# Rebalancing of the first-phase operand splits between Pool and DVE, with a reordering of the opening PE, DVE and Pool programs

A Trainium2 kernel in raw Bass, reviewed for correctness before it was run.

## The reference

~~~python
import numpy as np
import jax
import jax.numpy as jnp
def _softmax(x, axis=-1):
    return jax.nn.softmax(x, axis=axis)
def _gelu(x):
    return jax.nn.gelu(x, approximate=True)
def _silu(x):
    return jax.nn.silu(x)
def _sigmoid(x):
    return jax.nn.sigmoid(x)
def _layernorm(x, axis=-1, eps=1e-05):
    m = jnp.mean(x, axis=axis, keepdims=True)
    v = jnp.var(x, axis=axis, keepdims=True)
    return (x - m) / jnp.sqrt(v + eps)
def _scatter_add(tgt, idx, src, axis=0):
    return tgt.at[idx].add(src)
def _segment_sum(src, seg, n):
    return jax.ops.segment_sum(src, seg, n)
kernel_name = 'mk_xattn_ffn_d1_seqx_r8_f614dd'
def setup_inputs(seed: int=0):
    np.random.seed(seed)
    _w = jnp.asarray
    def _rec_inputs():
        import jax
        import jax.numpy as jnp
        _rk = jax.random.key(seed)
        x = -0.0003929 + 0.9999 * jax.random.normal(jax.random.fold_in(_rk, 1), (16, 64, 512), jnp.float32)
        _lenS = 64 - jax.random.randint(jax.random.fold_in(_rk, 7), (16,), 0, max(1, 64 // 4) + 1, jnp.int32)
        _lenS2 = 64 - jax.random.randint(jax.random.fold_in(_rk, 8), (16,), 0, max(1, 64 // 4) + 1, jnp.int32)
        _ctx_4096P = jax.random.normal(jax.random.fold_in(_rk, 11), (16, 16, 512), jnp.float32)
        _ctx_4096c = jax.random.dirichlet(jax.random.fold_in(_rk, 511), 0.3 * jnp.ones((16,), jnp.float32), (16, 64))
        _ctx_4096t = jnp.einsum('bsk,bkd->bsd', _ctx_4096c, _ctx_4096P)
        _ctx_4096t = _ctx_4096t * jax.lax.rsqrt(jnp.mean(jnp.square(_ctx_4096t)) + 1e-12) * 0.953939
        ctx_4096 = 2.81802e-05 + 1.00001 * (_ctx_4096t + 0.3 * jax.random.normal(jax.random.fold_in(_rk, 611), (16, 64, 512), jnp.float32))
        itok_BxS2_0_2047 = jax.random.randint(jax.random.fold_in(_rk, 12), (16, 64), 0, 256, jnp.int32)
        return (x, ctx_4096, itok_BxS2_0_2047)
    x, ctx_4096, itok_BxS2_0_2047 = _rec_inputs()
    def _L0_xattn_setup():
        import jax, jax.numpy as jnp
        import numpy as np
        HIDDEN = 512
        N_HEADS = 32
        N_KV_HEADS = 8
        HEAD_DIM = HIDDEN // N_HEADS
        N_REP = N_HEADS // N_KV_HEADS
        ROPE_THETA = 10000.0
        B, S = (2, 256)
        def _rotate_half(x):
            x1, x2 = jnp.split(x, 2, axis=-1)
            return jnp.concatenate((-x2, x1), axis=-1)
        def _rope_cos_sin(position_ids):
            inv_freq = 1.0 / ROPE_THETA ** (jnp.arange(0, HEAD_DIM, 2, dtype=jnp.float32) / HEAD_DIM)
            freqs = position_ids[..., None].astype(jnp.float32) * inv_freq
            emb = jnp.concatenate((freqs, freqs), axis=-1)
            return (jnp.cos(emb)[:, None, :, :], jnp.sin(emb)[:, None, :, :])
        key = jax.random.key(seed)
        ks = jax.random.split(key, 9)
        sc = 1.0 / np.sqrt(HIDDEN)
        query = jax.random.normal(ks[0], (B, S, HIDDEN), jnp.float32)
        key_t = jax.random.normal(ks[1], (B, S, HIDDEN), jnp.float32)
        value = jax.random.normal(ks[2], (B, S, HIDDEN), jnp.float32)
        position_ids = jnp.sort(jax.random.randint(ks[3], (B, S), 0, S), axis=-1)
        Wq = jax.random.normal(ks[4], (HIDDEN, N_HEADS * HEAD_DIM), jnp.float32) * sc
        Wk = jax.random.normal(ks[5], (HIDDEN, N_KV_HEADS * HEAD_DIM), jnp.float32) * sc
        Wv = jax.random.normal(ks[6], (HIDDEN, N_KV_HEADS * HEAD_DIM), jnp.float32) * sc
        Wo = jax.random.normal(ks[7], (N_HEADS * HEAD_DIM, HIDDEN), jnp.float32) * sc
        return {'query': query, 'key': key_t, 'value': value, 'position_ids': position_ids, 'Wq': Wq, 'Wk': Wk, 'Wv': Wv, 'Wo': Wo}
    _L0_xattn_all = _L0_xattn_setup()
    _L0_xattn_in = {k: v for k, v in _L0_xattn_all.items() if k in ('Wq', 'Wk', 'Wv', 'Wo')}
    del _L0_xattn_all
    def _L0_ffn_setup():
        import jax, jax.numpy as jnp
        import numpy as np
        IN_F = 512
        OUT_F = 512
        RANK = 8
        NUM_EXPERTS = 64
        TOP_K = 16
        ROUTER_DIM = 16
        ALPHA = 32
        SCALING = ALPHA / TOP_K
        BOTTLENECK = NUM_EXPERTS * RANK
        key = jax.random.key(seed)
        ks = jax.random.split(key, 5)
        x = jax.random.normal(ks[0], (4, 512, IN_F), dtype=jnp.float32)
        bound_a = float(np.sqrt(6.0 / IN_F))
        A_w = jax.random.uniform(ks[1], (BOTTLENECK, IN_F), jnp.float32, -bound_a, bound_a)
        B_w = jax.random.normal(ks[2], (OUT_F, BOTTLENECK), dtype=jnp.float32) * 0.02
        Wq_w = jax.random.normal(ks[3], (ROUTER_DIM, IN_F), dtype=jnp.float32) * 0.02
        keys = jax.random.normal(ks[4], (NUM_EXPERTS, ROUTER_DIM), dtype=jnp.float32) * 0.01
        return {'x': x, 'A_w': A_w, 'B_w': B_w, 'Wq_w': Wq_w, 'keys': keys}
    _L0_ffn_all = _L0_ffn_setup()
    _L0_ffn_in = {k: v for k, v in _L0_ffn_all.items() if k in ('A_w', 'B_w', 'Wq_w', 'keys')}
    del _L0_ffn_all
    return {'x': x, 'ctx_4096': ctx_4096, 'itok_BxS2_0_2047': itok_BxS2_0_2047, 'L0_xattn_Wq': _L0_xattn_in['Wq'], 'L0_xattn_Wk': _L0_xattn_in['Wk'], 'L0_xattn_Wv': _L0_xattn_in['Wv'], 'L0_xattn_Wo': _L0_xattn_in['Wo'], 'L0_ffn_A_w': _L0_ffn_in['A_w'], 'L0_ffn_B_w': _L0_ffn_in['B_w'], 'L0_ffn_Wq_w': _L0_ffn_in['Wq_w'], 'L0_ffn_keys': _L0_ffn_in['keys']}
def reference(x, ctx_4096, itok_BxS2_0_2047, L0_xattn_Wq, L0_xattn_Wk, L0_xattn_Wv, L0_xattn_Wo, L0_ffn_A_w, L0_ffn_B_w, L0_ffn_Wq_w, L0_ffn_keys):
    import jax
    import jax.numpy as jnp
    def _L0_xattn_ref(query, key, value, position_ids, Wq, Wk, Wv, Wo):
        import jax, jax.numpy as jnp
        import numpy as np
        HIDDEN = 512
        N_HEADS = 32
        N_KV_HEADS = 8
        HEAD_DIM = HIDDEN // N_HEADS
        N_REP = N_HEADS // N_KV_HEADS
        ROPE_THETA = 10000.0
        B, S = (2, 256)
        def _rotate_half(x):
            x1, x2 = jnp.split(x, 2, axis=-1)
            return jnp.concatenate((-x2, x1), axis=-1)
        def _rope_cos_sin(position_ids):
            inv_freq = 1.0 / ROPE_THETA ** (jnp.arange(0, HEAD_DIM, 2, dtype=jnp.float32) / HEAD_DIM)
            freqs = position_ids[..., None].astype(jnp.float32) * inv_freq
            emb = jnp.concatenate((freqs, freqs), axis=-1)
            return (jnp.cos(emb)[:, None, :, :], jnp.sin(emb)[:, None, :, :])
        nb, q_len, _ = query.shape
        q = jnp.einsum('bse,ef->bsf', query, Wq).reshape(nb, q_len, N_HEADS, HEAD_DIM).transpose(0, 2, 1, 3)
        k = jnp.einsum('bse,ef->bsf', key, Wk).reshape(nb, q_len, N_KV_HEADS, HEAD_DIM).transpose(0, 2, 1, 3)
        v = jnp.einsum('bse,ef->bsf', value, Wv).reshape(nb, q_len, N_KV_HEADS, HEAD_DIM).transpose(0, 2, 1, 3)
        cos, sin = _rope_cos_sin(position_ids)
        q = q * cos + _rotate_half(q) * sin
        k = k * cos + _rotate_half(k) * sin
        k = jnp.repeat(k, N_REP, axis=1)
        v = jnp.repeat(v, N_REP, axis=1)
        scale = 1.0 / jnp.sqrt(jnp.asarray(HEAD_DIM, q.dtype))
        scores = jnp.einsum('bhqd,bhkd->bhqk', q, k) * scale
        probs = jax.nn.softmax(scores, axis=-1)
        ctx = jnp.einsum('bhqk,bhkd->bhqd', probs, v)
        ctx = ctx.transpose(0, 2, 1, 3).reshape(nb, q_len, N_HEADS * HEAD_DIM)
        return jnp.einsum('bsf,fe->bse', ctx, Wo)
    def _L0_ffn_ref(x, A_w, B_w, Wq_w, keys):
        import jax, jax.numpy as jnp
        import numpy as np
        IN_F = 512
        OUT_F = 512
        RANK = 8
        NUM_EXPERTS = 64
        TOP_K = 16
        ROUTER_DIM = 16
        ALPHA = 32
        SCALING = ALPHA / TOP_K
        BOTTLENECK = NUM_EXPERTS * RANK
        q = jnp.einsum('bsd,rd->bsr', x, Wq_w)
        scores = jnp.einsum('bsr,er->bse', q, keys)
        top_vals, top_idx = jax.lax.top_k(scores, TOP_K)
        top_w = jax.nn.softmax(top_vals, axis=-1)
        gate = jnp.sum(jax.nn.one_hot(top_idx, NUM_EXPERTS, dtype=top_w.dtype) * top_w[..., None], axis=-2)
        z = jnp.einsum('bsd,nd->bsn', x, A_w)
        z = z.reshape(*z.shape[:-1], NUM_EXPERTS, RANK)
        z_gated = (z * gate[..., None]).reshape(*z.shape[:-2], BOTTLENECK)
        out = jnp.einsum('bsn,on->bso', z_gated, B_w) * SCALING
        return out
    x = x + _L0_xattn_ref(_layernorm(x, axis=-1), ctx_4096, ctx_4096, itok_BxS2_0_2047, L0_xattn_Wq, L0_xattn_Wk, L0_xattn_Wv, L0_xattn_Wo)
    x = x + _L0_ffn_ref(_layernorm(x, axis=-1), L0_ffn_A_w, L0_ffn_B_w, L0_ffn_Wq_w, L0_ffn_keys)
    return x
_drawn_inputs = setup_inputs
def setup_inputs(seed=0):
    import zlib
    import numpy as np
    out = dict(_drawn_inputs(seed))
    spreads = {}
    factors = {}
    for name, (base, spread) in spreads.items():
        noise = np.random.default_rng([zlib.crc32(name.encode()), seed]).standard_normal(out[name].shape)
        drawn = base * np.exp(spread * noise) if base else spread * noise
        out[name] = jnp.asarray(drawn.astype(out[name].dtype))
    for name, factor in factors.items():
        out[name] = (out[name] * factor).astype(out[name].dtype)
    return out
~~~

## The kernel before

This version passed the check below.

Parts that the change does not touch are left out, as marked.

~~~python
import numpy as np
import concourse.bass as bass
from concourse import mybir
from contextlib import ExitStack
F32 = mybir.dt.float32
F32R = mybir.dt.float32r
I32 = mybir.dt.int32
ALU = mybir.AluOpType
ACT = mybir.ActivationFunctionType
AX = mybir.AxisListType
P = 128
BATCH = 64
D = 512
DK = D // P
HD = 16
KVH = 8
REP = 4
RAW = 2
RAW_Q = 1
FIRST = 3
DIRECT = 4
XN = 6
PAIRS = KVH // 2
HALF_H = KVH // 2
ROWS = P // 2
QUAD = P // 4
KV = KVH * HD
E = 64
RANK = 8
TOP = 16
ROUTER = 16
AM = E + D
HALF = AM // 2
Z0 = HALF - E
TOKENS = 1024
T = TOKENS // P
J = HD // 2
EPS = 1e-5
SCALE = float(HD) ** -0.5
GATE_SCALE = 32 / TOP
STEPS = 12
WARM = 9
TAKEN = -3.0e38
MAGIC = 1.5 * 2.0 ** 23
TWO_PI = 2 * np.pi
PI_A = float(np.round(TWO_PI * 2 ** 8) / 2 ** 8)
PI_B = float(np.round((TWO_PI - PI_A) * 2 ** 20) / 2 ** 20)
PI_C = float(np.float32(TWO_PI - PI_A - PI_B))
PI_LOW = float(np.nextafter(np.float32(np.pi), np.float32(0)))
def build(nc, x, xT, cT, pos, wq, wqT, wkv, wo, aT, router, bT, out):
    ctx = ExitStack()
    with ctx:
        def sb(name, shape, dt=F32):
            return ctx.enter_context(nc.sbuf_tensor(name, shape, dt))
        def pb(name, shape):
            return ctx.enter_context(nc.psum_tensor(name, shape, F32))
        def sem(name):
            return ctx.enter_context(nc.semaphore(name))
        x_sb = sb("x_sb", [P, XN, D])
        cT_in = sb("cT_in", [P, 2, DK, P])
        wq_sb = sb("wq_sb", [P, DK, D])
        wkv_sb = sb("wkv_sb", [P, DK, 2 * KV])
        pos_sb = sb("pos_sb", [P, T], I32)
        wq_hi, wq_lo = sb("wq_hi", [P, DK, D], F32R), sb("wq_lo", [P, DK, D], F32R)
        wkv_hi, wkv_lo = sb("wkv_hi", [P, DK, 2 * KV], F32R), sb("wkv_lo", [P, DK, 2 * KV], F32R)
        wo_hi, wo_lo = sb("wo_hi", [P, REP, D], F32R), sb("wo_lo", [P, REP, D], F32R)
        am_hi, am_lo = sb("am_hi", [P, DK, AM], F32R), sb("am_lo", [P, DK, AM], F32R)
# ... lines 68 to 126 left out
        ps_w0, ps_w1 = pb("ps_w0", [P, D]), pb("ps_w1", [P, D])
        ps_t0, ps_t1 = pb("ps_t0", [P, D]), pb("ps_t1", [P, D])
        k_a = ps_w1[:, 2 * KV:3 * KV]
        ps_o = ps_s[:, 0:2, :]
        ROUTE = ps_s[:, :, 0:E]
        def z_bank(t, half):
            if t == T - 1:
                return ps_s[:, half, 0:HALF]
            if half == 0 or t < T - 4:
                return ps_w1[:, 0:HALF]
            return ps_w0[:, 0:HALF] if t == T - 4 else ps_s[:, 3, 0:HALF]
        def x2_of(t):
            return (x2[:, 0, :], x2[:, 1, :], wq_sb[:, 0, :])[t % 3]
        SUMS = ps_t1[:]
        def wqT_of(k):
            return (xT_raw[:].rearrange("p k q -> p (k q)"), res[:], z_sb, zg)[k]
        def inv_of(t):
            return ps_s[:, 0, 0:2 * HD].rearrange("p (h u) -> p h u", h=2) if t < T - 2 else inv_late[:]
        def x2T_of(t):
            return (x2T_hi, x2T_lo) if t < T - 1 else (xT_hi, xT_lo)
        def zT_of(t):
            return (xT_hi, xT_lo) if t == T - 2 else (zT_hi, zT_lo)
        def x2T_bank(t):
            return ps_t0 if t == T - 1 else ps_t1
        def y_bank(t):
            return ps_w1[:] if t < T - 1 else ps_s[:, 2, :]
        def xhT_bank(t):
            return ps_t1 if t == 1 or t > FIRST else ps_t0
        def kT_bank(t):
            return (ps_t1 if t < FIRST else ps_t0)[:, 0:P]
        def mT_bank(t):
            return ps_s[:, 3, 0:2 * P]
        def up_of(t):
            return (ps_w0 if t < T - 2 else ps_w1)[:]
        def up_bank(half):
            return (ps_w0, ps_t0)[half][:, 0:D // 2]
        ld_pos, ld_router, ld_wo, ld_am, ld_b = (sem("ld_" + n) for n in ("pos", "router", "wo", "am", "b"))
        ld_x = [sem(f"ld_x{t}") for t in range(T)]
        ld_c = [sem(f"ld_c{t}") for t in range(T)]
        ld_wq = [sem(f"ld_wq{k}") for k in range(DK)]
        ld_xT = {t: sem(f"ld_xT{t}") for t in range(DIRECT, T)}
        ld_wkv = [sem(f"ld_wkv{half}") for half in range(2)]
        wq_sum_ok, sums_ps, sums_ok = (sem(n) for n in ("wq_sum_ok", "sums_ps", "sums_ok"))
        ld_wqT = [sem(f"ld_wqT{k}") for k in range(DK)]
        cs_q_ok, q_mean_ok = sem("cs_q_ok"), sem("q_mean_ok")
        warm_ok, ident_ok, mask_ok, pick_ok = sem("warm_ok"), sem("ident_ok"), sem("mask_ok"), sem("pick_ok")
        sel_ok, const_ok, mask_step = sem("sel_ok"), sem("const_ok"), sem("mask_step")
        v_ones = sem("v_ones")
        rope_step, cs_ok = sem("rope_step"), sem("cs_ok")
        wq_h, wq_l, wkv_h, wkv_l = sem("wq_h"), sem("wq_l"), sem("wkv_h"), sem("wkv_l")
        wo_h, wo_l, am_h, am_l, b_h, b_l = (sem(n) for n in ("wo_h", "wo_l", "am_h", "am_l", "b_h", "b_l"))
        route_ps, route_ok = sem("route_ps"), sem("route_ok")
        stat1, rstd1_ok, shift1_ok = sem("stat1"), sem("rstd1_ok"), sem("shift1_ok")
        xh_ok, xhT_ps = sem("xh_ok"), sem("xhT_ps")
        x_raw_ok, x_hi_ok, x_lo_ok = sem("x_raw_ok"), sem("x_hi_ok"), sem("x_lo_ok")
        c_hi_ok, c_lo_ok = sem("c_hi_ok"), sem("c_lo_ok")
        kv_ps, q_ps = sem("kv_ps"), sem("q_ps")
        k_rot, v_st_ok = sem("k_rot"), sem("v_st_ok")
        q_rot, q_r_ok = sem("q_rot"), sem("q_r_ok")
        kT_ps, kT_hi_ok, kT_lo_ok = sem("kT_ps"), sem("kT_hi_ok"), sem("kT_lo_ok")
        qT_ps, qT_hi_ok, qT_lo_ok = sem("qT_ps"), sem("qT_hi_ok"), sem("qT_lo_ok")
        k_bd_ok, v_bd_ok = sem("k_bd_ok"), sem("v_bd_ok")
        s_ps, max_ok, m_hi_ok, m_lo_ok = sem("s_ps"), sem("max_ok"), sem("m_hi_ok"), sem("m_lo_ok")
        m_ps, mT_ok, sT_ps, exp_ok = sem("m_ps"), sem("mT_ok"), sem("sT_ps"), sem("exp_ok")
        o_ps, o_step, o_ok = sem("o_ps"), sem("o_step"), sem("o_ok")
        oT_hi_ok, oT_lo_ok = sem("oT_hi_ok"), sem("oT_lo_ok")
        y_ps, x2_ok, mean2_ok, x2_c_ok = sem("y_ps"), sem("x2_ok"), sem("mean2_ok"), sem("x2_c_ok")
        stat2, rstd2_ok = sem("stat2"), sem("rstd2_ok")
        x2T_ps, x2T_hi_ok, x2T_lo_ok = sem("x2T_ps"), sem("x2T_hi_ok"), sem("x2T_lo_ok")
        z_ps, s_ok, z_ok = sem("z_ps"), sem("s_ok"), sem("z_ok")
        top_step, e_ok, zg_ok = sem("top_step"), sem("e_ok"), sem("zg_ok")
        zT_ps, zT_hi_ok, zT_lo_ok = sem("zT_ps"), sem("zT_hi_ok"), sem("zT_lo_ok")
        up_ps, res_ok, stored = sem("up_ps"), sem("res_ok"), sem("stored")
        block = ctx.enter_context(nc.Block())
        @block.sync
        def _(sp):
            def load_x(t):
                if t >= XN:
                    sp.wait_ge(x2_ok, t - XN + 1)
                sp.dma_start(x_sb[:, t % XN, :], x[t]).then_inc(ld_x[t], 16)
            def load_xT(t):
                if t == DIRECT:
                    sp.wait_ge(wq_sum_ok, 1)
                else:
                    sp.wait_ge(x_lo_ok, t - RAW_Q)
                sp.dma_start(xT_raw[:], xT[t]).then_inc(ld_xT[t], 16)
            def load_wqT(k):
                if k == 0:
                    sp.wait_ge(q_ps, RAW)
                elif k == 2:
                    sp.wait_ge(wo_l, REP)
                sp.dma_start(wqT_of(k), wqT[:, k, :]).then_inc(ld_wqT[k], 16)
            def load_c(t):
                if t >= 2:
                    sp.wait_ge(kv_ps, t - 1)
                sp.dma_start(cT_in[:, t % 2], cT[t]).then_inc(ld_c[t], 16)
            def store(t):
                sp.wait_ge(res_ok, t + 1)
                sp.dma_start(out[t], res[:]).then_inc(stored, 16)
            load_x(0)
            for half in range(2):
                ks = slice(2 * half, 2 * half + 2)
                sp.dma_start(wkv_sb[:, ks, :], wkv[:, ks, :]).then_inc(ld_wkv[half], 16)
            for k in range(DK):
                sp.dma_start(wq_sb[:, k, :], wq[:, k, :]).then_inc(ld_wq[k], 16)
            load_x(1)
            load_c(1)
# ... lines 234 to 267 left out
        def _(pool):
            def split_lo(lo, raw, hi, high, low, k):
                pool.wait_ge(high, k + 1)
                pool.tensor_tensor(lo[:, k, :], raw[:, k, :], hi[:, k, :].bitcast(F32),
# ... lines 272 to 312 left out
                    .broadcast_to([P, 2, HALF_H, BATCH]),
                    half_mask[:].unsqueeze(1).unsqueeze(3).broadcast_to([P, 2, HALF_H, BATCH]),
                    ALU.mult).then_inc(k_bd_ok, 1)
            def o_low(t):
                pool.wait_ge(oT_hi_ok, t + 1)
                pool.tensor_tensor(oT_lo[:], o_n[:].rearrange("p (b r q) -> p r b q", b=2, r=REP),
                                   oT_hi[:].bitcast(F32), ALU.subtract).then_inc(oT_lo_ok, 1)
            def deviation2(t):
                pool.wait_ge(stat2, 3 * t + 3)
                if t >= 1:
                    pool.wait_ge(top_step, STEPS * t)
                    pool.wait_ge(e_ok, t)
                pool.tensor_tensor(rstd2[:], ve2[:], neg_half[:], ALU.pow).then_inc(rstd2_ok, 1)
            def gated(t):
                pool.wait_ge(top_step, STEPS * t + STEPS)
                pool.wait_ge(z_ok, 2 * t + 2)
                if t >= 1:
                    pool.wait_ge(zT_ps, t)
                pool.tensor_tensor(zg.rearrange("p (e r) -> p e r", r=RANK),
                                   z_sb.rearrange("p (e r) -> p e r", r=RANK),
                                   gate[:].unsqueeze(2).broadcast_to([P, E, RANK]),
                                   ALU.mult).then_inc(zg_ok, 1)
            pool.memset(ident[:], 0.0).then_inc(mask_step, 1)
            pool.memset(head_mask[:], SCALE).then_inc(mask_step, 1)
            for j in range(J):
                f = np.float32(1.0) / np.float32(10000.0) ** np.float32(2 * j / HD)
                pool.memset(freq[:, j:j + 1], float(f)).then_inc(const_ok, 1)
            pool.memset(half_pi[:], float(np.pi / 2)).then_inc(const_ok, 1)
            pool.memset(neg_half[:], -0.5).then_inc(const_ok, 1)
            pool.wait_ge(mask_step, 2)
            pool.affine_select(out=ident[:], in_=ident[:], compare_op=ALU.not_equal, fill=1.0, base=0,
                               pattern=[[-1, P]], channel_multiplier=1).then_inc(ident_ok, 1)
            pool.affine_select(out=head_mask[:], in_=head_mask[:], compare_op=ALU.is_ge, fill=0.0, base=0,
                               pattern=[[-HD, KVH]], channel_multiplier=1).then_inc(mask_step, 1)
            pool.memset(v_bd[:], 1.0).then_inc(v_ones, 1)
            pool.wait_ge(mask_step, 3)
            pool.affine_select(out=head_mask[:], in_=head_mask[:], compare_op=ALU.is_ge, fill=0.0, base=HD - 1,
                               pattern=[[HD, KVH]], channel_multiplier=-1).then_inc(mask_step, 1)
            pool.memset(pick[:], 0.0).then_inc(pick_ok, 1)
            pool.wait_ge(mask_step, 4)
            pool.tensor_tensor(half_mask[:], head_mask[:, 0:HALF_H], head_mask[:, HALF_H:KVH], ALU.add)\
                .then_inc(mask_ok, 1)
            pool.wait_ge(pick_ok, 1)
            pool.affine_select(out=pick[:], in_=pick[:], compare_op=ALU.not_equal, fill=1.0, base=0,
                               pattern=[[-(QUAD + 2), PAIRS], [-2 * KVH, 2], [-KVH, 2], [-1, 2]],
                               channel_multiplier=1).then_inc(pick_ok, 1)
            def first():
                deviation1(0)
                pool.wait_ge(rope_step, 9)
                for k in range(DK):
                    split_lo(wkv_lo, wkv_sb, wkv_hi, wkv_h, wkv_l, k)
                split_lo(wq_lo, wq_sb, wq_hi, wq_h, wq_l, 0)
                deviation1(1)
                split_lo(wq_lo, wq_sb, wq_hi, wq_h, wq_l, 1)
                k_blocks(0, 0)
                k_blocks(0, 1)
                split_lo(wq_lo, wq_sb, wq_hi, wq_h, wq_l, 2)
                split_lo(wq_lo, wq_sb, wq_hi, wq_h, wq_l, 3)
                deviation1(2)
                c_low(2)
                split_lo(wo_lo, wo_sb, wo_hi, wo_h, wo_l, 0)
                k_blocks(1, 0)
                rotated_q(1)
                k_blocks(1, 1)
            def second():
                deviation1(3)
                split_lo(wo_lo, wo_sb, wo_hi, wo_h, wo_l, 1)
                split_lo(wo_lo, wo_sb, wo_hi, wo_h, wo_l, 2)
                split_lo(wo_lo, wo_sb, wo_hi, wo_h, wo_l, 3)
                split_lo(am_lo, am_sb, am_hi, am_h, am_l, 0)
                o_low(0)
                split_lo(am_lo, am_sb, am_hi, am_h, am_l, 1)
                split_lo(am_lo, am_sb, am_hi, am_h, am_l, 2)
                rotated_q(2)
                c_low(3)
                k_blocks(2, 0)
                k_blocks(2, 1)
                split_lo(am_lo, am_sb, am_hi, am_h, am_l, 3)
            def step(i):
                f, n, p = i - 2, i + 1, i + 2
                if p >= DIRECT:
                    deviation1(p)
                if f >= 0:
                    gated(f)
                else:
                    split_lo(b_lo, b_sb, b_hi, b_h, b_l, 0)
                deviation2(i - 1)
                o_low(i)
                k_blocks(p, 0)
                k_blocks(p, 1)
                if p + 1 < T:
                    x_low(p + 1)
                rotated_q(p)
                if p + 1 < T:
                    c_low(p + 1)
                if f < 0:
                    for k in range(1, DK):
                        split_lo(b_lo, b_sb, b_hi, b_h, b_l, k)
            def last():
                l, m, a, z = T - 1, T - 2, T - 3, T - 4
                gated(z)
                deviation2(a)
                o_low(m)
# ... lines 416 to 426 left out
        def _(act):
# ... lines 428 to 550 left out
            def first():
                act.wait_ge(const_ok, J + 1)
                act.activation(preload[:, 0:1], half_pi[:], ACT.Sin)
                for k in range(DK):
                    act.wait_ge(ld_wkv[k // 2], 16)
                    split_hi(wkv_hi, wkv_sb, wkv_h, k)
                x_raw(0)
                act.wait_ge(rope_step, 9)
# ... lines 559 to 563 left out
                for k in range(2):
                    act.wait_ge(ld_wq[k], 16)
                    split_hi(wq_hi, wq_sb, wq_h, k)
                values_out(0)
                act.activation(preload[:, 1:2], half_pi[:], ACT.Exp)
                k_high(0)
                act.wait_ge(ld_wq[2], 16)
                split_hi(wq_hi, wq_sb, wq_h, 2)
                normalise(1)
                act.wait_ge(ld_wq[3], 16)
                split_hi(wq_hi, wq_sb, wq_h, 3)
                x_high(1)
                q_high(0)
# ... lines 577 to 688 left out
        def _(dve):
            def split_lo(lo, raw, hi, high, low, k):
                dve.wait_ge(high, k + 1)
                dve.tensor_tensor(lo[:, k, :], raw[:, k, :], hi[:, k, :].bitcast(F32), ALU.subtract)\
# ... lines 693 to 715 left out
            def rotate_k(t):
# ... lines 717 to 727 left out
                dve.tensor_tensor(k_r[:], k_a, k_b[:], ALU.add).then_inc(k_rot, 1)
            def k_low(t):
                dve.wait_ge(kT_hi_ok, t + 1)
                if t >= 1:
# ... lines 732 to 734 left out
            def rotate_q(t):
                H = REP * KVH
# ... lines 737 to 750 left out
                dve.tensor_tensor(q_b[:].rearrange("p (h s j) -> p h s j", h=H, s=2), w[:, :, ::-1, :],
                                  angles(HD, t, H), ALU.mult).then_inc(q_rot, 1)
            def q_low(t):
                dve.wait_ge(qT_hi_ok, t + 1)
                dve.tensor_tensor(qT_lo[:, t % 2].rearrange("p b r q -> p r b q"),
# ... lines 756 to 879 left out
                dve.tensor_tensor(lo[:], ps_t1[:].rearrange("p (k q) -> p k q", k=DK),
                                  hi[:].bitcast(F32), ALU.subtract).then_inc(zT_lo_ok, 1)
            def result(t):
                dve.wait_ge(up_ps, t + 1)
                if t == 0:
                    dve.wait_ge(wq_sum_ok, 2)
                else:
                    dve.wait_ge(stored, 16 * t)
                dve.tensor_tensor(res[:], up_of(t), x2_of(t), ALU.add).then_inc(res_ok, 1)
            def first():
                dve.memset(warm[:], 0.0).then_inc(warm_ok, 1)
                dve.wait_ge(ld_x[0], 16)
                dve.bn_stats(bn1[:], x_sb[:, 0, :]).then_inc(stat1, 1)
                dve.wait_ge(ld_pos, 16)
                dve.tensor_copy(pos_f[:], pos_sb[:]).then_inc(rope_step, 1)
                dve.wait_ge(stat1, 1)
                dve.bn_aggr(mv1[:], bn1[:]).then_inc(stat1, 1)
                dve.wait_ge(stat1, 2)
                dve.tensor_scalar_add(ve1[:], mv1[:, 1:2], EPS).then_inc(stat1, 1)
                dve.wait_ge(rope_step, 1)
                dve.wait_ge(const_ok, J)
                dve.tensor_tensor(ang[:], pos_f[:].unsqueeze(2).broadcast_to([P, T, J]),
                                  freq[:].unsqueeze(1).broadcast_to([P, T, J]), ALU.mult).then_inc(rope_step, 1)
                dve.wait_ge(rope_step, 2)
                dve.tensor_scalar(turns[:], ang[:], float(1 / TWO_PI), MAGIC, ALU.mult, ALU.add)\
                   .then_inc(rope_step, 1)
                dve.wait_ge(rope_step, 3)
                dve.tensor_scalar(turns[:], turns[:], MAGIC, None, ALU.subtract).then_inc(rope_step, 1)
                dve.wait_ge(rope_step, 4)
                dve.scalar_tensor_tensor(rem[:, 0], turns[:], -PI_A, ang[:], ALU.mult, ALU.add).then_inc(rope_step, 1)
                dve.wait_ge(rstd1_ok, 1)
                dve.tensor_scalar(xh[:], x_sb[:, 0, :], mv1[:, 0:1], rstd1[:], ALU.subtract, ALU.mult)\
                   .then_inc(xh_ok, 1)
                dve.wait_ge(rope_step, 5)
                dve.scalar_tensor_tensor(rem[:, 1], turns[:], -PI_B, rem[:, 0], ALU.mult, ALU.add)\
                   .then_inc(rope_step, 1)
                dve.wait_ge(rope_step, 6)
                dve.scalar_tensor_tensor(rem[:, 2], turns[:], -PI_C, rem[:, 1], ALU.mult, ALU.add)\
                   .then_inc(rope_step, 1)
                dve.wait_ge(rope_step, 7)
                dve.tensor_scalar(rem[:, 2], rem[:, 2], PI_LOW, -PI_LOW, ALU.min, ALU.max).then_inc(rope_step, 1)
                dve.wait_ge(rope_step, 8)
                dve.scalar_tensor_tensor(abs_r[:], rem[:, 2], -1.0, rem[:, 2], ALU.mult, ALU.max)\
                   .then_inc(rope_step, 1)
                dve.wait_ge(pick_ok, 2)
                dve.reduce_sum(pick_sum[:], pick[:].rearrange("p c j b h -> p b h c j"), AX.XY).then_inc(sel_ok, 1)
                dve.wait_ge(sel_ok, 1)
                dve.tensor_copy(sel[:].rearrange("p b (h k) -> p b h k", h=2),
                                pick_sum[:].unsqueeze(3).broadcast_to([P, 2, 2, BATCH])).then_inc(sel_ok, 1)
                dve.wait_ge(cs_ok, 4)
                rotate_k(0)
                statistics1(1)
                k_low(0)
                dve.wait_ge(q_ps, 1)
                H = REP * KVH
                w = ps_w0[:].rearrange("p (h s j) -> p h s j", h=H, s=2)
                dve.tensor_tensor(q_b[:].rearrange("p (h s j) -> p h s j", h=H, s=2), w[:, :, ::-1, :],
                                  table(HD, 0, H), ALU.mult).then_inc(q_rot, 1)
                dve.wait_ge(q_rot, 1)
                dve.tensor_tensor(w, w, table(0, 0, H), ALU.mult).then_inc(q_rot, 1)
                dve.wait_ge(q_rot, 2)
                dve.tensor_tensor(q_r[:].rearrange("p (r k d) -> p k r d", r=REP, k=KVH),
                                  ps_w0[:].rearrange("p (k r d) -> p k r d", r=REP, k=KVH),
                                  q_b[:].rearrange("p (k r d) -> p k r d", r=REP, k=KVH),
                                  ALU.add).then_inc(q_r_ok, 1)
                rotate_k(1)
                x_low(1)
                q_low(0)
                statistics1(2)
                top(0, 0)
                top(0, 1)
                m_parts(0)
                k_low(1)
                rotate_q(1)
                x_low(2)
                statistics1(3)
            def second():
                rotate_k(2)
                q_low(1)
                attend(0)
                top(1, 0)
                top(1, 1)
                m_parts(1)
                k_low(2)
                rotate_q(2)
                x_low(3)
                residual(0)
                statistics2(0)
            def step(i):
                f, g, n, p = i - 2, i - 1, i + 1, i + 2
                if p >= DIRECT:
                    statistics1(p)
                if f >= 0:
                    route(f)
                    x2_low(g)
                attend(i, lambda: q_low(n))
                rotate_k(p)
                top(n, 0)
                if f >= 0:
                    rotate_q(p)
                top(n, 1)
                k_low(p)
                if f < 0:
                    m_parts(n)
                    x2_low(g)
                    rotate_q(p)
                else:
                    m_parts(n)
                    z_low(f)
                residual(i)
                statistics2(i)
                if f >= 0:
                    result(f)
            def last():
                l, m, a, z = T - 1, T - 2, T - 3, T - 4
                def maxima():
                    top(l, 0)
# ... lines 997 to 999 left out
                    route(a)
                route(z, lambda: q_low(l))
                x2_low(a)
                attend(m, maxima)
                result(z)
                attend(l)
                residual(m)
                statistics2(m)
                x2_low(m)
                residual(l)
                x2_centre_last()
                statistics2(l)
                route(m, lambda: x2_low(l))
                z_low(a)
                route(l, lambda: z_low(m))
                gated_last()
                result(a)
                z_low(l)
                result(m)
                result_last()
            first()
            second()
            for i in range(1, T - 2):
                step(i)
            last()
        @block.tensor
        def _(pe):
            def product(dst, hi, lo, w_hi, w_lo, cols, chunks=range(DK)):
                for k in chunks:
                    pe.matmul(dst, hi(k), w_hi[:, k, cols], start=(k == 0), stop=False)
                    pe.matmul(dst, hi(k), w_lo[:, k, cols], start=False, stop=False)
                    mm = pe.matmul(dst, lo(k), w_hi[:, k, cols], start=False, stop=(k == DK - 1))
                return mm
            def high_part(dst, hi, w_hi, w_lo, cols, chunks=range(DK)):
                for k in chunks:
                    pe.matmul(dst, hi(k), w_hi[:, k, cols], start=(k == 0), stop=False)
                    pe.matmul(dst, hi(k), w_lo[:, k, cols], start=False, stop=False)
            def low_part(dst, lo, w_hi, cols, chunks=range(DK)):
                for k in chunks:
                    mm = pe.matmul(dst, lo(k), w_hi[:, k, cols], start=False, stop=(k == DK - 1))
                return mm
            def chunk(t):
                return lambda k: t[:, k, :]
            def turn(dst, src, n):
                for k in range(n):
                    mm = pe.transpose(dst[:, P * k:P * (k + 1)], src[:, P * k:P * (k + 1)], ident[:])
                return mm
            def keep_warm(bank, n):
                for _ in range(n):
                    pe.matmul(bank, warm[:, 0:P], warm[:], start=True, stop=True)
            def turn_xh(t):
                pe.wait_ge(xh_ok, t + 1)
                turn(xhT_bank(t), xh, DK).then_inc(xhT_ps, 1)
            def kv_high(t):
                if t == RAW:
                    pe.wait_ge(wkv_l, DK)
                    pe.wait_ge(v_st_ok, t)
                pe.wait_ge(c_hi_ok, t - RAW + 1)
                high_part(ps_w1[:, 0:2 * KV], chunk(cT_hi), wkv_hi, wkv_lo, slice(0, 2 * KV))
            def kv_low(t):
                pe.wait_ge(c_lo_ok, t - RAW + 1)
                low_part(ps_w1[:, 0:2 * KV], chunk(cT_lo), wkv_hi, slice(0, 2 * KV)).then_inc(kv_ps, 1)
            def project_kv(t):
                kv_high(t)
                kv_low(t)
            def turn_k(t):
                pe.wait_ge(k_rot, 3 * t + 3)
                pe.transpose(kT_bank(t), k_r[:], ident[:]).then_inc(kT_ps, 1)
            def project_q(t, chunks):
                if t == RAW_Q:
                    pe.wait_ge(wq_l, chunks[-1] + 1)
                    pe.wait_ge(q_r_ok, 1)
                pe.wait_ge(x_hi_ok, t - RAW_Q + 1)
                pe.wait_ge(x_lo_ok, t - RAW_Q + 1)
                return product(ps_w0[:], chunk(xT_hi), chunk(xT_lo), wq_hi, wq_lo, slice(0, D), chunks)
            def sum_columns():
                pe.wait_ge(wq_sum_ok, DK)
                for k in range(DK):
                    mm = pe.transpose(SUMS[:, P * k:P * (k + 1)], sums[:, k:k + 1].broadcast_to([P, P]), ident[:])
                mm.then_inc(sums_ps, 1)
            def q_high_part(t, chunks):
                pe.wait_ge(wq_l, chunks[-1] + 1)
                pe.wait_ge(x_hi_ok, t - RAW_Q + 1)
                pe.wait_ge(q_r_ok, 1)
                high_part(ps_w0[:], chunk(xT_hi), wq_hi, wq_lo, slice(0, D), chunks)
            def q_low_part(t, chunks):
                pe.wait_ge(x_lo_ok, t - RAW_Q + 1)
                low_part(ps_w0[:], chunk(xT_lo), wq_hi, slice(0, D), chunks)
            def turn_q(t):
                pe.wait_ge(q_r_ok, t + 1)
                pe.wait_ge(kT_lo_ok, t + 1)
                turn(ps_t0, q_r, REP).then_inc(qT_ps, 1)
            def scores(t, b):
                pe.wait_ge(qT_hi_ok, t + 1)
                pe.wait_ge(qT_lo_ok, t + 1)
                pe.wait_ge(k_bd_ok, 2 * t + 2)
                if t >= 1:
                    if b == 0:
                        pe.wait_ge(exp_ok, 4 * t)
                    else:
                        pe.wait_ge(o_step, 3 * t if t < T - 1 else 3 * t - 2)
                for rp in range(2):
                    for n, (q, k) in enumerate(((qT_hi, k_bd_hi), (qT_hi, k_bd_lo), (qT_lo, k_bd_hi))):
                        for half in range(2):
                            rows = slice(ROWS * half, ROWS * (half + 1))
# ... lines 1105 to 1156 left out
                if t == 1:
                    pe.wait_ge(sums_ok, 1)
                turn(x2T_bank(t), x2_c, DK).then_inc(x2T_ps, 1)
            def down_high(t, half):
                if t == 0:
                    pe.wait_ge(am_l, DK)
                pe.wait_ge(x2T_hi_ok, t + 1)
                high_part(z_bank(t, half), chunk(x2T_of(t)[0]), am_hi, am_lo, slice(HALF * half, HALF * (half + 1)))
            def down_low(t, half):
                pe.wait_ge(x2T_lo_ok, t + 1)
                low_part(z_bank(t, half), chunk(x2T_of(t)[1]), am_hi, slice(HALF * half, HALF * (half + 1)))\
                    .then_inc(z_ps, 1)
            def project_down(t, half):
                down_high(t, half)
                down_low(t, half)
            def turn_zg(t):
                pe.wait_ge(zg_ok, t + 1 if t < T - 1 else T + 1)
                turn(ps_t1, zg, DK).then_inc(zT_ps, 1)
            def up_high(t, chunks=range(DK)):
                if t == 0:
                    pe.wait_ge(b_l, DK)
                pe.wait_ge(zT_hi_ok, t + 1)
                high_part(up_of(t), chunk(zT_of(t)[0]), b_hi, b_lo, slice(0, D), chunks)
            def up_low(t):
                pe.wait_ge(zT_lo_ok, t + 1)
                low_part(up_of(t), chunk(zT_of(t)[1]), b_hi, slice(0, D)).then_inc(up_ps, 1)
            def raw_kv(t, chunks=range(DK)):
                pe.wait_ge(ld_c[t], 16)
                if t >= 1:
                    pe.wait_ge(v_st_ok, t)
                for k in chunks:
                    mm = pe.matmul(ps_w1[:, 0:2 * KV], cT_in[:, t % 2, k, :], wkv_sb[:, k, :],
                                   start=(k == 0), stop=(k == DK - 1))
                return mm
            def raw_q(t, k):
                pe.wait_ge(x_raw_ok, t + 1)
                return pe.matmul(ps_w0[:], xT_raw[:, k, :], wq_sb[:, k, :], start=(k == 0), stop=(k == DK - 1))
            def first():
                pe.wait_ge(warm_ok, 1)
                keep_warm(ps_t1[:], WARM)
                pe.wait_ge(ident_ok, 1)
                pe.wait_ge(ld_wkv[0], 16)
                raw_kv(0, [0, 1])
                turn_xh(0)
                pe.wait_ge(ld_wkv[1], 16)
                raw_kv(0, [2, 3]).then_inc(kv_ps, 1)
                for k in range(DK):
                    pe.wait_ge(ld_wq[k], 16)
                    mm = raw_q(0, k)
                    if k == 2:
                        turn_k(0)
                mm.then_inc(q_ps, 1)
                raw_kv(1).then_inc(kv_ps, 1)
                pe.wait_ge(kT_lo_ok, 1)
                turn_xh(1)
                turn_q(0)
                pe.wait_ge(ld_router, 16)
                for k in range(DK):
                    rows = slice(QUAD * k, QUAD * (k + 1))
                    mm = pe.matmul(ROUTE[:, k, :], router_sb[rows, 0:P], router_sb[rows, P:P + E], start=True, stop=True)
                mm.then_inc(route_ps, 1)
                q_high_part(1, [0, 1])
                pe.wait_ge(route_ok, 1)
                scores(0, 0)
                scores(0, 1)
                turn_k(1)
                q_low_part(1, [0, 1])
                project_q(1, [2, 3]).then_inc(q_ps, 1)
                pe.wait_ge(qT_lo_ok, 1)
                turn_xh(2)
                turn_m(0)
                kv_high(2)
            def second():
                pe.wait_ge(sel_ok, 2)
                turned_scores(0)
                kv_low(2)
                pe.wait_ge(q_rot, 4)
                project_q(2, [0, 1])
                turn_q(1)
                values(0)
                project_q(2, [2])
                turn_k(2)
                project_q(2, [3]).then_inc(q_ps, 1)
                pe.wait_ge(qT_lo_ok, 2)
                turn_xh(3)
                scores(1, 0)
                scores(1, 1)
                pe.wait_ge(v_st_ok, 3)
                out_high(0)
                out_low_part(0, [0, 1])
                turn_m(1)
                out_low_part(0, [2, 3]).then_inc(y_ps, 1)
            def step(i):
                f, g, n, p = i - 2, i - 1, i + 1, i + 2
                turned_scores(i)
                if f >= 0:
                    pe.wait_ge(x2_ok, i)
                    project_down(f, 0)
                    if f >= 1:
                        pe.wait_ge(res_ok, f)
                    else:
                        pe.wait_ge(q_rot, 2 * p)
                    project_q(p, [0, 1])
                    pe.wait_ge(z_ok, 2 * f + 1)
                    project_down(f, 1)
                    turn_x2(g)
                else:
                    pe.wait_ge(q_rot, 2 * p)
                    project_q(p, [0, 1, 2])
                values(i)
                turn_q(n)
                if f < 0:
                    turn_x2(g)
# ... lines 1270 to 1278 left out
                if f >= 0:
                    pe.wait_ge(x2T_lo_ok, i)
                    turn_zg(f)
                    turn_k(p)
                project_q(p, [3]).then_inc(q_ps, 1)
                if f < 0:
                    turn_k(p)
                pe.wait_ge(v_st_ok, p + 1)
                project_out(i)
# ... lines 1288 to 1296 left out
            def last():
# ... lines 1298 to 1300 left out
                project_down(z, 0)
                turn_q(l)
                pe.wait_ge(res_ok, z)
                pe.wait_ge(q_rot, 2 * T)
# ... lines 1305 to 1363 left out
def kernel(x, ctx_4096, itok_BxS2_0_2047, L0_xattn_Wq, L0_xattn_Wk, L0_xattn_Wv, L0_xattn_Wo,
# ... lines 1365 to 1393 left out
    ins = [nc.dram_tensor(n, a.shape, mybir.dt.from_np(a.dtype), kind="ExternalInput").ap()
           for n, a in arrays.items()]
    out = nc.dram_tensor("out", (T, P, D), F32, kind="ExternalOutput").ap()
# ... lines 1397 to 1400 left out
~~~

## The change

The change shortens the start of the kernel. Two of the four low-part splits of the key/value weights move from Pool to DVE under a new semaphore `wkv_l_late`, so Pool reaches the query-weight splits sooner. On PE the first query projection is no longer interrupted by `turn_k(0)`, and the router products fill the wait before `turn_q(0)`. On DVE `k_low(0)` moves behind the first query product, and `q_low(0)` is issued ahead of `x_low(1)` so that the first scores can start earlier.

~~~diff
--- before.py
+++ after.py
@@ -172,9 +172,9 @@
         warm_ok, ident_ok, mask_ok, pick_ok = sem("warm_ok"), sem("ident_ok"), sem("mask_ok"), sem("pick_ok")
         sel_ok, const_ok, mask_step = sem("sel_ok"), sem("const_ok"), sem("mask_step")
         v_ones = sem("v_ones")
         rope_step, cs_ok = sem("rope_step"), sem("cs_ok")
-        wq_h, wq_l, wkv_h, wkv_l = sem("wq_h"), sem("wq_l"), sem("wkv_h"), sem("wkv_l")
+        wq_h, wq_l, wkv_h, wkv_l, wkv_l_late = (sem(n) for n in ("wq_h", "wq_l", "wkv_h", "wkv_l", "wkv_l_late"))
         wo_h, wo_l, am_h, am_l, b_h, b_l = (sem(n) for n in ("wo_h", "wo_l", "am_h", "am_l", "b_h", "b_l"))
         route_ps, route_ok = sem("route_ps"), sem("route_ok")
         stat1, rstd1_ok, shift1_ok = sem("stat1"), sem("rstd1_ok"), sem("shift1_ok")
         xh_ok, xhT_ps = sem("xh_ok"), sem("xhT_ps")
@@ -358,13 +358,13 @@
                                channel_multiplier=1).then_inc(pick_ok, 1)
             def first():
                 deviation1(0)
                 pool.wait_ge(rope_step, 9)
-                for k in range(DK):
+                for k in range(2):
                     split_lo(wkv_lo, wkv_sb, wkv_hi, wkv_h, wkv_l, k)
                 split_lo(wq_lo, wq_sb, wq_hi, wq_h, wq_l, 0)
+                split_lo(wq_lo, wq_sb, wq_hi, wq_h, wq_l, 1)
                 deviation1(1)
-                split_lo(wq_lo, wq_sb, wq_hi, wq_h, wq_l, 1)
                 k_blocks(0, 0)
                 k_blocks(0, 1)
                 split_lo(wq_lo, wq_sb, wq_hi, wq_h, wq_l, 2)
                 split_lo(wq_lo, wq_sb, wq_hi, wq_h, wq_l, 3)
@@ -925,27 +925,29 @@
                 dve.reduce_sum(pick_sum[:], pick[:].rearrange("p c j b h -> p b h c j"), AX.XY).then_inc(sel_ok, 1)
                 dve.wait_ge(sel_ok, 1)
                 dve.tensor_copy(sel[:].rearrange("p b (h k) -> p b h k", h=2),
                                 pick_sum[:].unsqueeze(3).broadcast_to([P, 2, 2, BATCH])).then_inc(sel_ok, 1)
+                split_lo(wkv_lo, wkv_sb, wkv_hi, wkv_h, wkv_l_late, 2)
+                split_lo(wkv_lo, wkv_sb, wkv_hi, wkv_h, wkv_l_late, 3)
                 dve.wait_ge(cs_ok, 4)
                 rotate_k(0)
                 statistics1(1)
-                k_low(0)
                 dve.wait_ge(q_ps, 1)
                 H = REP * KVH
                 w = ps_w0[:].rearrange("p (h s j) -> p h s j", h=H, s=2)
                 dve.tensor_tensor(q_b[:].rearrange("p (h s j) -> p h s j", h=H, s=2), w[:, :, ::-1, :],
                                   table(HD, 0, H), ALU.mult).then_inc(q_rot, 1)
+                k_low(0)
                 dve.wait_ge(q_rot, 1)
                 dve.tensor_tensor(w, w, table(0, 0, H), ALU.mult).then_inc(q_rot, 1)
                 dve.wait_ge(q_rot, 2)
                 dve.tensor_tensor(q_r[:].rearrange("p (r k d) -> p k r d", r=REP, k=KVH),
                                   ps_w0[:].rearrange("p (k r d) -> p k r d", r=REP, k=KVH),
                                   q_b[:].rearrange("p (k r d) -> p k r d", r=REP, k=KVH),
                                   ALU.add).then_inc(q_r_ok, 1)
                 rotate_k(1)
+                q_low(0)
                 x_low(1)
-                q_low(0)
                 statistics1(2)
                 top(0, 0)
                 top(0, 1)
                 m_parts(0)
@@ -1051,9 +1053,10 @@
                 pe.wait_ge(xh_ok, t + 1)
                 turn(xhT_bank(t), xh, DK).then_inc(xhT_ps, 1)
             def kv_high(t):
                 if t == RAW:
-                    pe.wait_ge(wkv_l, DK)
+                    pe.wait_ge(wkv_l, 2)
+                    pe.wait_ge(wkv_l_late, 2)
                     pe.wait_ge(v_st_ok, t)
                 pe.wait_ge(c_hi_ok, t - RAW + 1)
                 high_part(ps_w1[:, 0:2 * KV], chunk(cT_hi), wkv_hi, wkv_lo, slice(0, 2 * KV))
             def kv_low(t):
@@ -1202,20 +1205,19 @@
                 raw_kv(0, [2, 3]).then_inc(kv_ps, 1)
                 for k in range(DK):
                     pe.wait_ge(ld_wq[k], 16)
                     mm = raw_q(0, k)
-                    if k == 2:
-                        turn_k(0)
                 mm.then_inc(q_ps, 1)
+                turn_k(0)
                 raw_kv(1).then_inc(kv_ps, 1)
                 pe.wait_ge(kT_lo_ok, 1)
                 turn_xh(1)
-                turn_q(0)
                 pe.wait_ge(ld_router, 16)
                 for k in range(DK):
                     rows = slice(QUAD * k, QUAD * (k + 1))
                     mm = pe.matmul(ROUTE[:, k, :], router_sb[rows, 0:P], router_sb[rows, P:P + E], start=True, stop=True)
                 mm.then_inc(route_ps, 1)
+                turn_q(0)
                 q_high_part(1, [0, 1])
                 pe.wait_ge(route_ok, 1)
                 scores(0, 0)
                 scores(0, 1)
~~~

## The check

The check is the build for the chip, then a run in the instruction-level simulator with its race detector on. The run must end, and the outputs must be finite and agree with the reference within bounds. The ways it can end:

A. it passes
B. a data race: two accesses to the same memory (SBUF, PSUM or DRAM) that nothing orders, a PSUM bank conflict among them
C. a semaphore race: a wait that different increments can meet, or an increment or clear that is not ordered with a wait and can change what the wait sees
D. deadlock or hang: instructions wait on each other for ever, whether the build finds the cycle, the simulator stops, or the run times out
E. NaN or inf turns up in an output or on the way
F. wrong values: finite, but they differ from the reference by more than the check allows
G. a read of memory that was never written or still holds another tile's data, or an access out of bounds
H. the build refuses the kernel: no space, an operand or instruction that the hardware rules do not allow, or a check of the builder such as low-precision accumulation
I. the chip stops the program with an error

## The review, before the run

**PSUM bank `ps_t1`, tile 1 (highest risk).**
- `xhT_bank(1)` is `ps_t1` (`t == 1`), so `turn_xh(1)` fills the whole bank.
- ACT's `x_high(1)` and DVE's `x_low(1)` must then read it. The body of DVE's `x_low` is not shown. The DVE copy exists for tiles 1 to 3, which come through PSUM, while Pool, which cannot read PSUM, has its own `x_low` for the directly loaded tiles. So `x_low(1)` almost certainly subtracts `xT_hi` from `ps_t1`.
- The next PE writer of the bank is `turn_k(1)`, because `kT_bank(1)` is `ps_t1[:, 0:P]` (`t < FIRST`). Its only own wait is `pe.wait_ge(k_rot, 6)`.

Before the change DVE ran `rotate_k(1)`, `x_low(1)`, `q_low(0)`. PE waits `qT_lo_ok >= 1` in `scores(0, 0)`, ahead of `turn_k(1)`. That wait covered `x_low(1)` only because `q_low(0)` followed it on DVE.

Now the order is `rotate_k(1)`, `q_low(0)`, `x_low(1)`. The PE waits ahead of `turn_k(1)` give:
- `kT_lo_ok >= 1`, `q_r_ok >= 1` and `k_rot >= 6` come from DVE work before `q_low(0)`.
- `qT_lo_ok >= 1` comes from `q_low(0)`, now before `x_low(1)`.
- `x_hi_ok >= 1` and `qT_hi_ok >= 1` come from ACT and cover only ACT's read.
- `wq_l >= 2` and `k_bd_ok >= 2` come from Pool work before `deviation1(2)`, so they do not carry `statistics1(2)`, which follows `x_low(1)`.
- `x_lo_ok >= 1` is waited in `q_low_part(1, [0, 1])`, one line after `turn_k(1)`, which is too late.

The remaining path is `route_ok`, whose producer is hidden, most likely ACT. It would help only if ACT ran `normalise(2)` before evacuating the router product. That would hold the first scores behind `deviation1(2)`, so it is unlikely.

The 24 score matmuls probably give `x_low(1)` time to finish. No semaphore says so, however, and the detector judges ordering. Same-bank PE-write against DVE-read is also what the Trainium skill's PSUM page says must be guarded by semaphore.

**`wkv_lo` and its counts.** Pool raises `wkv_l` to 2, and DVE raises `wkv_l_late` to 2 after `wkv_h >= 3` and `>= 4`. `kv_high(2)` waits for both before reading all four chunks. Each semaphore has one producer. A hidden wait on `wkv_l` for `DK` would hang, but none is visible.

**`turn_k(0)` moved.** It still precedes `raw_kv(1)`, so the `k_rot >= 3` wait still protects `ps_w1` and `k_a`. `turn_xh(1)` still follows `kT_lo_ok >= 1`. Safe.

**`k_low(0)` moved.** It still precedes `rotate_k(1)`, and its chain through `kT_hi_ok` and `kT_ps` protects `k_r`. It waits for `turn_k(0)`, which needs only `rotate_k(0)`. No cycle.

**`turn_q(0)` after the router products.** `ps_t0` was drained by `x_raw(0)` before `raw_q`, and `q_r_ok` implies that. The router loop needs only its load and writes `ps_s`. ACT's `x_high(1)` and `q_high(0)` are still fed in order. Safe.

**`ps_t0` for tile 2.** `turn_xh(2)` follows `qT_lo_ok >= 1`. `turn_q(1)` follows `project_q(2, [0, 1])`, which waits `x_lo_ok >= 2`. Safe, and this is the kind of guard that tile 1 now lacks.

**Pool reorder.** `split_lo` for `wq_lo` chunk 1 waits `wq_h >= 2`, which ACT produces before `normalise(1)`. `deviation1(1)` then waits on `statistics1(1)`, which does not depend on it. No cycle.

**Numerics and shapes.** The same subtractions run on another engine with the same operands, and every `wkv_lo` chunk is written before it is read.

Least trusted place: the swap of `q_low(0)` and `x_low(1)` on DVE against `turn_k(1)` on PE.

Chances: A 0.10, B 0.82, C 0.01, D 0.03, E 0.005, F 0.02, G 0.005, H 0.005, I 0.005.

Forecast: B

## The result

The version failed with a data race.

~~~text
PsumBankConflict: PSUM bank conflict (core 0): PE WRITE(ps_t1) and the earlier DVE READ(ps_t1) both use PSUM bank 7, partitions 0-31, and nothing orders them: the earlier instruction is DVE instruction #33 and engine PE is only synchronized with DVE instructions through #32. Two engines may not access one 2048-byte PSUM bank within the same 32-partition quadrant at the same time, reads included and whether or not their bytes overlap (here partitions 0-127 on DVE and 0-127 on PE): the bank is one single-ported RAM per partition and the hardware does not arbitrate. On trn2 the NEFF runs to completion and NRT reports TRAINIUM_NC_ERROR_TYPE_PSUM_COLLISION (NRT_EXEC_COMPLETED_WITH_ERR, code 1004), a colliding read can return corrupted data and a colliding Activation or DVE write is mostly dropped; measured for every pairing of a PE write, an Activation read or write and a DVE read or write in one block, clean across quadrants and across banks. Order the two with a semaphore wait, or put them on different banks. (neuron-cc's scheduler fences such pairs, in a pass concourse does not run; Tile serializes the accesses to each PSUM bank.)
Prior Instruction I-985 : DVE TensorTensor wait:S[x_hi_ok]>=1 out=[dt.float32r@xT_lo_set:[[512, 128], [1, 512]]] in=[dt.float32@ps_t1_set:[[512, 128], [1, 512]], dt.float32@xT_hi_set:[[512, 128], [1, 512]]] op=AluOpType.subtract  update:S[x_lo_ok]++1
Current Instruction I-1805 :  PE Matmult wait:S[k_rot]>=6 out=[dt.float32@ps_t1_set:[[512, 128], [1, 128]]] in=[dt.float32@ident_set:[[128, 128], [1, 128]], dt.float32@k_r_set:[[128, 128], [1, 128]]] start_tensor_calc=True stop_tensor_calc=True is_transpose=True tile_size=(128, 128) tile_position=(0, 0)  update:S[kT_ps]++1
~~~

## The repair

A later version passed the same check. Against the failing version:

~~~diff
--- before.py
+++ after.py
@@ -939,20 +939,20 @@
                 k_low(0)
                 dve.wait_ge(q_rot, 1)
                 dve.tensor_tensor(w, w, table(0, 0, H), ALU.mult).then_inc(q_rot, 1)
                 dve.wait_ge(q_rot, 2)
                 dve.tensor_tensor(q_r[:].rearrange("p (r k d) -> p k r d", r=REP, k=KVH),
                                   ps_w0[:].rearrange("p (k r d) -> p k r d", r=REP, k=KVH),
                                   q_b[:].rearrange("p (k r d) -> p k r d", r=REP, k=KVH),
                                   ALU.add).then_inc(q_r_ok, 1)
                 rotate_k(1)
+                x_low(1)
                 q_low(0)
-                x_low(1)
                 statistics1(2)
                 top(0, 0)
                 top(0, 1)
                 m_parts(0)
                 k_low(1)
                 rotate_q(1)
                 x_low(2)
                 statistics1(3)
             def second():
~~~

## Why

The fault comes from the swap of two DVE lines in `first()`. The old order was `rotate_k(1)`, `x_low(1)`, `q_low(0)`. The failing order is `rotate_k(1)`, `q_low(0)`, `x_low(1)`.

`turn_xh(1)` writes the transposed tile 1 into `ps_t1`, because `xhT_bank(t)` returns `ps_t1` for `t == 1`. `x_low(1)` reads that bank, as I-985 shows: a subtract from `ps_t1_set` into `xT_lo_set`, waiting `x_hi_ok >= 1` and raising `x_lo_ok`. The next PE writer of the bank is `turn_k(1)`, since `kT_bank(1)` is `ps_t1[:, 0:P]`. That is I-1805: a transpose of `k_r_set` into 128 columns of `ps_t1_set`, waiting `k_rot >= 6`, which is `3 * t + 3` for t = 1.

`turn_k(1)` waits only for `rotate_k(1)`, which precedes `x_low(1)` in both versions. The order once came from an earlier PE wait. `scores(0, 0)` waits `qT_lo_ok >= 1`, and `q_low(0)`, which raises it, came after `x_low(1)` on DVE. With the swap that increment comes one instruction too soon. The wait that names the read directly, `x_lo_ok >= 1`, stands in `q_low_part(1, [0, 1])`, the line after `turn_k(1)`.

The message's numbers fit a count of `first()` on DVE:
- The memset through the `sel` copy are #1 to #16.
- The two moved splits are #17 and #18.
- `rotate_k(0)` is #19 to #21, and `statistics1(1)` is #22 to #24.
- The `q_b` product is #25, `k_low(0)` is #26, the product on `w` is #27, and `q_r` is #28.
- `rotate_k(1)` is #29 to #31, `q_low(0)` is #32, and `x_low(1)` is #33.

This counts compute instructions from 1. It takes three for `rotate_k`, from `3 * t + 3`. It takes three for `statistics1`, as in the open-coded tile 0. It takes one each for `k_low` and `q_low`. The body of `statistics1` is left out, and the others are left out in part. "Only synchronized with DVE instructions through #32" then means through `q_low(0)`, one short of the read.

The repair moves `x_low(1)` back before `q_low(0)` and touches nothing else. `qT_lo_ok >= 1` again lies behind the read in the DVE's in-order stream, so PE cannot reach `turn_k(1)` until the read is done. This cures the race and does not merely hide it. The rest of the change stays in the version that passed and has nothing to do with the fault: `wkv_l_late`, the Pool reorder, `k_low(0)` behind the first query product, `turn_k(0)` after the projection, and `turn_q(0)` after the router products.

A repair that keeps the new DVE order would be `pe.wait_ge(x_lo_ok, 1)` before `turn_k(1)` (not run).

The evidence does not settle whether the two accesses would really meet in time. The score matmuls stand between the `qT_lo_ok` wait and `turn_k(1)`.

## On a chip

It can do harm on a chip. The Trainium skill's PSUM page and the tool message both say that a PE write and a DVE read on one bank and quadrant at the same time raise `PSUM_COLLISION` (status 1004) and can corrupt the read. The write also covers columns 0 to 127, which `x_low(1)` reads too, so by the code a read after the write would subtract from key data and put the result into `xT_lo`; how often the two would overlap is not shown.

## The review in hindsight

The forecast of B was right, and it named the exact pair, `x_low(1)` on DVE and `turn_k(1)` on PE. The deciding step was the line "That wait covered `x_low(1)` only because `q_low(0)` followed it on DVE." It treated a wait on one buffer's semaphore as the unstated guard of another buffer's bank, then went through the other PE waits it listed ahead of `turn_k(1)` for a second path.

The body of DVE's `x_low` is left out, and the review inferred its read of `ps_t1` from the split of work between Pool and DVE. The message confirms that inference.

The review left `route_ok` open as an unlikely path. The run closes it: PE knew DVE only through #32, so no wait carried the read.

## What to carry to other kernels

When two instructions on one engine are swapped, list every semaphore raised by the one that used to come later and ask which earlier accesses its waiters were relying on. A wait may protect a PSUM bank that has nothing to do with the buffer its semaphore is named after. For each PE write into a reused bank, find, for each other engine that used the bank, a wait before it in program order on a compute instruction's increment that comes with or after that engine's last access; the right wait one line later does not help.
